# Decoder layer: decayed attention, softmax cross-attention, layer norms and feed-forward matmul

A Trainium2 kernel in raw Bass, and a series of changes to it. Each change is traced through the code, then its result is given.

The kernel runs five hand-written engine programs, ordered by explicit semaphores, over 2048 tokens held as 16 tiles of 128. The attention part handles the tokens in two halves and the heads in eight groups, splits the fp32 operands of its projections into a high and a low float32r part, and accumulates products in PSUM banks. Its last steps already start the cross-attention of the first two tiles. A second part then loops over `PAIRS` = 16 tiles: the tensor engine transposes probabilities and multiplies, the scalar engine does the exponentials and the high copies, and the vector engine does the row maxima, the low parts and the additions. Each PSUM bank passes between engines through counts such as `turned`, `xn3_hi_ready` and `out_ready`.

## The inputs

The reference program's inputs, by name, type and shape:

~~~text
x: float32 [32, 64, 512]
ctx_4096: float32 [32, 64, 512]
L0_attn_qkv_w: float32 [12288, 512]
L0_attn_out_w: float32 [512, 4096]
L0_attn_gate_w: float32 [4096, 512]
L0_attn_norm_w: float32 [4096]
L0_xattn_Wq: float32 [64, 64]
L0_xattn_bq: float32 [64]
L0_xattn_Wk: float32 [64, 64]
L0_xattn_bk: float32 [64]
L0_xattn_Wv: float32 [64, 64]
L0_xattn_bv: float32 [64]
L0_ffn_identity: float32 [512, 512]
~~~

## The kernel

This version passes the check below. Parts that the changes do not touch are left out, as marked.

~~~python
from collections import namedtuple
from contextlib import ExitStack
import numpy as np
import concourse.bass as bass
from concourse import mybir
from concourse.alu_op_type import AluOpType as ALU
ACT = mybir.ActivationFunctionType
AX = mybir.AxisListType
F32 = mybir.dt.float32
F32R = mybir.dt.float32r
P = 128
B, SEQ, D = 32, 64, 512
TOKENS = B * SEQ
TILES = TOKENS // P
CH = D // P
HEADS, HD = 32, 128
HG = 2
QUADS = HEADS // (2 * HG)
TB = 4
BT = TOKENS // TB
TT = BT // P
HT = 2 * TT
EPS = 1e-5
SHIFT = 16
LAYER_IDX, N_LAYERS = 1, 32
# ... lines 26 to 35 left out
class Cross:
# ... lines 37 to 73 left out
    def load_x(self, sp, n):
        sp.dma_start(self.xr[:, n * TT:(n + 1) * TT], self.x_t[n]).then_inc(self.x_back[n], 16)
# ... lines 76 to 89 left out
    def q_high(self, act, t, at):
        act.wait_ge(self.S["qk_mm"], t + 1)
        self.nc.scalar.activation(self.q_hi[:, t % 2], self.bank[:, at], ACT.Identity,
                                  bias=self.bias[:, 0:1]).then_inc(self.S["q_hi_ready"], 1)
    def k_high(self, act, t, at):
        act.wait_ge(self.S["qk_mm"], t + 1)
        self.nc.scalar.activation(self.k_hi[:, t % 2], self.bank[:, at], ACT.Identity,
                                  bias=self.bias[:, 1:2]).then_inc(self.S["k_hi_ready"], 1)
    def exps(self, act, t, j, i, at):
        act.wait_ge(self.S["max_ready"], t * CH + (j + 1))
        self.nc.scalar.activation(self.prob[t % 2][:, i, j], self.bank[:, at], ACT.Exp,
                                  bias=self.minus_max[:, t % 2, j, i:i + 1],
                                  accum_out=self.row_sum[:, t % 2, j, i:i + 1]).then_inc(self.S["exp_ready"], 1)
    def normed(self, act, n, i, t, dst):
        act.wait_ge(self.S[f"ln{n}_rstd"], t + 1)
        self.nc.scalar.activation(dst, self.x1[:, t], ACT.Identity, bias=self.shift[:, i:i + 1],
                                  scale=self.rstd[:, i:i + 1]).then_inc(self.S[f"xn{n}_ready"], 1)
    def mean_squares(self, dve, half, at):
        tiles = slice(half * HT, (half + 1) * HT)
        dve.wait_ge(self.S["summed"], half + 1)
        self.nc.vector.tensor_scalar(self.ms[:, tiles], self.bank[:, at, tiles], 1.0 / (HEADS * HD), EPS, ALU.mult,
                                     ALU.add).then_inc(self.S["ms_ready"], 1)
    def row_max(self, dve, t, j, pair):
        dve.wait_ge(self.S["s_mm"], t * CH + (j + 1))
        a, b = range(8)[pair]
        if b == a + 1:
            m = self.nc.vector.tensor_reduce(self.minus_max[:, t % 2, j], self.bank[:, pair], AX.X, ALU.max, negate=True)
        else:
            for i in range(2):
                m = self.nc.vector.tensor_reduce(self.minus_max[:, t % 2, j, i:i + 1], self.bank[:, (a, b)[i]], AX.X,
                                                 ALU.max, negate=True)
        m.then_inc(self.S["max_ready"], 1)
    def q_low(self, dve, t, at):
        dve.wait_ge(self.S["q_hi_ready"], t + 1)
        self.nc.vector.scalar_tensor_tensor(out=self.q_lo[:, t % 2], in0=self.bank[:, at], scalar=self.bias[:, 0:1],
                                            in1=self.q_hi[:, t % 2].bitcast(F32), op0=ALU.add, op1=ALU.subtract)\
            .then_inc(self.S["q_ready"], 1)
    def k_low(self, dve, t, at):
        dve.wait_ge(self.S["k_hi_ready"], t + 1)
        self.nc.vector.scalar_tensor_tensor(out=self.k_lo[:, t % 2], in0=self.bank[:, at], scalar=self.bias[:, 1:2],
                                            in1=self.k_hi[:, t % 2].bitcast(F32), op0=ALU.add, op1=ALU.subtract)\
            .then_inc(self.S["k_ready"], 1)
    def inverse(self, dve, t):
        dve.wait_ge(self.S["exp_ready"], 2 * CH * (t + 1))
        self.nc.vector.reciprocal(self.row_inv[:, t % 2], self.row_sum[:, t % 2]).then_inc(self.S["inv_ready"], 1)
    def make_x1(self, dve, t):
# ... lines 136 to 142 left out
        dve.wait_ge(self.S["x1_ready"], t + 1)
    def layernorm(self, dve, n, i, t):
        self.nc.vector.bn_stats(self.stats[:, i], self.x1[:, t]).then_inc(self.S[f"ln{n}_stats"], 1)
        dve.wait_ge(self.S[f"ln{n}_stats"], t + 1)
        self.nc.vector.bn_aggr(self.mv[:, i], self.stats[:, i]).then_inc(self.S[f"ln{n}_var"], 1)
    def keep_values(self, dve, t, at):
        dve.wait_ge(self.S["v_mm"], t + 1)
        self.nc.vector.tensor_copy(self.v[:, t % 2], self.bank[:, at].rearrange("p (c n) -> p c n", c=CH))\
            .then_inc(self.S["v_ready"], 1)
    def project_qk(self, pe, t, at_q, at_k):
        pe.wait_ge(self.ctx_landed[t % 2], 48 * (t // 2 + 1))
        for r in range(2):
            rows, other = slice(r * SEQ, (r + 1) * SEQ), slice((1 - r) * SEQ, (2 - r) * SEQ)
            self.nc.tensor.matmul(self.bank[rows, at_q], self.wq[rows, rows], self.ctx[rows, t % 2], start=True,
                                  stop=True)
            m = self.nc.tensor.matmul(self.bank[other, at_k], self.wk[rows, rows], self.crossed[rows, t % 2],
                                      start=True, stop=True)
        m.then_inc(self.S["qk_mm"], 1)
    def scores(self, pe, t, j, pair):
        if j == 0:
            pe.wait_ge(self.S["q_ready"], t + 1)
            pe.wait_ge(self.S["k_ready"], t + 1)
        for n, (a, b) in enumerate(((self.q_hi, self.k_hi), (self.q_lo, self.k_hi), (self.q_hi, self.k_lo))):
            for i in range(2):
                s = slice(i * SEQ, (i + 1) * SEQ)
                m = self.nc.tensor.matmul(self.bank[:, range(8)[pair][i]], a[s, t % 2, j * P:(j + 1) * P],
                                          b[s, t % 2], start=(n == 0), stop=(n == 2))
        m.then_inc(self.S["s_mm"], 1)
    def values(self, pe, t, at):
        pe.wait_ge(self.S["xn2_ready"], t + 1)
        for c in range(CH):
            s = slice(c * P, (c + 1) * P)
            m = self.nc.tensor.matmul(self.bank[:, at, s], self.xn2[:, s], self.wv[:, :], start=True, stop=True)
        m.then_inc(self.S["v_mm"], 1)
def decoder_layer(nc, x, ctx_in, w_pairs, w_out, norm_w, decay, ident_in, wq_in, wk_in, wv_in, bq_in, bk_in,
                  bv_in, eye_in, out):
    with ExitStack() as both:
        def sb(stack, name, shape, dt=F32):
            return stack.enter_context(nc.sbuf_tensor(name, shape, dt))
        def sem(name):
            return both.enter_context(nc.semaphore(name))
        bank = both.enter_context(nc.psum_tensor("bank", [P, 8, 512], F32))
# ... lines 185 to 216 left out
def attention(nc, sb, sem, bank, attn_acc, sq_acc, ident, ones, cross, x, w_pairs, w_out, norm_w, decay, ident_in):
    with ExitStack() as own:
        x_hi = sb(own, "x_hi", [P, 7, 2, BT], F32R)
        x_lo = sb(own, "x_lo", [P, 7, 2, BT], F32R)
        def weights(name, room=0):
            return sb(own, name, [P, 14 * P + room], F32R)
        def from_column(tensor, first):
            return tensor[:, first:first + 14 * P].rearrange("p (r n) -> p r n", r=7)
        wb_hi, wb_lo = weights("w_hi_b"), weights("w_lo_b", SHIFT)
# ... lines 226 to 237 left out
        wo_lo = sb(own, "wo_lo", [P, HG, D], F32R)
        gate = sb(own, "gate", [P, HG, 2, BT])
        y_hi = sb(own, "y_hi", [P, HG, BT], F32R)
        y_lo = sb(own, "y_lo", [P, HG, BT], F32R)
        sq = sb(own, "sq", [P, 2, HG, BT])
        wa_hi = weights("w_hi_a", SHIFT)
        w_hi = [from_column(t, 0) for t in (wa_hi, wb_hi, wc_hi)]
        w_lo = [from_column(t, 0) for t in (wa_lo, wb_lo, wc_lo)]
        v_hi = from_column(wa_hi, SHIFT), w_hi[1]
        v_lo = w_lo[0], from_column(wb_lo, SHIFT)
        minus_half, spare_sums = cross.minus_half, cross.spare
        A11, A12, A22, S3, S1, S2, S4 = range(7)
        B11, B21, B22, T1, T2, T3, T4N = range(7)
        CHAIN, SECOND, THIRD = 2, 3, 4
        PRODUCTS = ((A11, B11, CHAIN, "first"), (A12, B21, SECOND, "only"), (S2, T2, CHAIN, "more"),
# ... lines 253 to 255 left out
        SILU = {VA: 0, VB: 1, QK0: 2, QK1: 3, QK2: 4, QK3: 5}
        LAST = QUADS - 1
# ... lines 258 to 265 left out
        hi_a, hi_b, hi_c, hi_o = (sem(n) for n in ("hi_a", "hi_b", "hi_c", "hi_o"))
        w_a, w_b, w_c, w_o = (sem(n) for n in ("w_a", "w_b", "w_c", "w_o"))
        stats_done, var_ready, eps_added, rstd_ready = (sem(n) for n in ("stats_done", "var_ready", "eps_added",
                                                                         "rstd_ready"))
        xn_ready, t_made, x_turned, x_hi_ready, x_ready = (sem(n) for n in ("xn_ready", "t_made", "x_turned",
                                                                            "x_hi_ready", "x_ready"))
        p_mm, snapped, c_added, c_sig = (sem(n) for n in ("p_mm", "snapped", "c_added", "c_sig"))
        silu_ready, c22_ready = sem("silu_ready"), sem("c22_ready")
        s_mm, scores_ready, pv_mm = (sem(n) for n in ("s_mm", "scores_ready", "pv_mm"))
        sq_made, sq_added = sem("sq_made"), sem("sq_added")
        y_made, y_hi_ready, y_ready = (sem(n) for n in ("y_made", "y_hi_ready", "y_ready"))
        out_mm, out_added = sem("out_mm"), sem("out_added")
        x_t = x.rearrange("b s d -> (b s) d").rearrange("(t p) d -> t p d", p=P)
        x_rest = x.rearrange("b s d -> (b s) d").rearrange("(k t p) d -> k p t d", t=HT, p=P)
        def at(d, n):
            return type(d) is int and d == n
        def count(half, d, per, more):
            return d * per + (half * QUADS * per + more)
        def normed(half, p):
            return [attn_acc[:, half * HT + p + TT * row, c * 2 * P:(c + 1) * 2 * P] for row in range(2) for c in range(2)]
# ... lines 286 to 289 left out
        def piece(half, p, r):
            b11, b21, b12, b22 = normed(half, p)
            t1, t2, t3, t4n = summed(p)
            return ((b11, b21), (b22, t1), (t2, t3), (t4n,))[r]
        def whole(*tiles):
            return tuple((p, r) for p in tiles for r in range(4))
        WITH_VALUES = whole(2)[:3], whole(2)[3:] + whole(3)[:2], whole(3)[2:]
        def x_part(tensor, r, p):
            return tensor[:, 2 * r:min(2 * r + 2, 7), :, p * P:(p + 1) * P]
        def turned_part(half, p, r):
            n = 2 if r < 3 else 1
            return bank[:, turn_bank(half, p, r), 0:n * 2 * P].rearrange("p (b c n) -> p b c n", b=n, c=2)
        def turn_bank(half, p, r):
            if half == 1 and p >= 2:
                return (0, 1, 7)[(4 * (p - 2) + r) % 3]
            return ((0, 1, 5, 6), (CHAIN, SECOND, THIRD, 7))[half][r]
        def out_bank(i):
            return (0, 1, 0, 1, 0, 1, 5, 6)[i]
# ... lines 308 to 323 left out
        def sync(sp):
            def load(raw, src, landed):
                sp.dma_start(raw[:, 0:4], src.rearrange("p (r n) -> p r n", r=4)).then_inc(landed, 16)
            sp.dma_start(ident[:, :], ident_in).then_inc(const_landed, 16)
            for p in range(TT):
                for t in (p, p + TT):
# ... lines 330 to 387 left out
        def gpsimd(pool):
# ... lines 389 to 391 left out
            def inv_roots(cols, n, nth):
                pool.wait_ge(var_ready, n)
                nc.gpsimd.tensor_scalar(rstd[:, cols], mv[:, cols, 1], EPS, None, ALU.add).then_inc(eps_added, 1)
                pool.wait_ge(eps_added, nth)
                nc.gpsimd.tensor_tensor(rstd[:, cols], rstd[:, cols], minus_half[:, cols],
                                        ALU.pow).then_inc(rstd_ready, 1)
            def token_sums(half, p):
# ... lines 399 to 402 left out
                if half == 1 and p >= 2:
                    pool.wait_ge(s_mm, count(0, LAST, 4, 4))
                nc.gpsimd.tensor_tensor(t1, b12, b11, ALU.subtract).then_inc(t_made, 1)
                nc.gpsimd.tensor_tensor(t3, b22, b12, ALU.subtract).then_inc(t_made, 1)
                pool.wait_ge(t_made, n + 1)
                nc.gpsimd.tensor_tensor(t2, b22, t1, ALU.subtract).then_inc(t_made, 1)
                pool.wait_ge(t_made, n + 3)
                nc.gpsimd.tensor_tensor(t4n, b21, t2, ALU.subtract).then_inc(t_made, 1)
            def mix(raw, done, n):
                nc.gpsimd.tensor_tensor(raw[:, S1], raw[:, S3], raw[:, A22], ALU.add).then_inc(done, 1)
# ... lines 413 to 493 left out
        def scalar(act):
# ... lines 495 to 522 left out
            def cut_out(half, d, s):
                last = s == 1 and half == 1 and at(d, LAST)
                act.wait_ge(raw1_landed, count(half, d, 80, 16 * ((3, 6)[s] - last)))
                if s or before(half, d):
                    act.wait_ge(out_mm, count(half, d, 16, 8 * s))
                for h in range(HG):
                    i = nc.scalar.activation(wo_hi[:, h], raw1[:, 2 * h:2 * h + 2].rearrange("p r n -> p (r n)"),
                                             ACT.Copy, scale=normw[:, bass.ds(d * 2 * HG + (s * HG + h), 1)])
                i.then_inc(hi_o, 1)
            def snapshot(half, d, call, dst, nth):
                act.wait_ge(p_mm, count(half, d, 56, 7 * call + (1, 3, 4)[nth]))
                nc.scalar.activation(dst, shaped(call, bank[:, (CHAIN, CHAIN, THIRD)[nth]]),
                                     ACT.Copy).then_inc(snapped, 1)
            def project(half, d, call, first_gap=None, second_gap=None, third_gap=None):
                snapshot(half, d, call, result(call, 0, 0), 0)
# ... lines 538 to 562 left out
            def project_gate(half, d, call, first_gap):
# ... lines 564 to 574 left out
                nc.scalar.activation(gate[:, 1, 0], bank[:, CHAIN], ACT.Sigmoid).then_inc(c_sig, 1)
            def square(half, d, s, b):
                if b == 0:
                    act.wait_ge(c22_ready, count(half, d, 6, (4, 6)[s]))
                if s or before(half, d):
                    act.wait_ge(sq_added, count(half, d, 8, 4 * s + 2 * b - 2))
                for top in range(2):
                    act.wait_ge(pv_mm, count(half, d, 8, 4 * s + 2 * b + top + 1))
                    nc.scalar.activation(by_tokens(sq[:, b], top), y_part(b, top), ACT.Square).then_inc(sq_made, 1)
            def y_high(half, d, s, b):
                if b == 1:
                    act.wait_ge(out_mm, count(half, d, 16, 8 * s + TT))
                for top in range(2):
                    act.wait_ge(y_made, count(half, d, 8, 4 * s + 2 * b + top + 1))
                    nc.scalar.activation(by_tokens(y_hi, top), y_part(b, top), ACT.Copy).then_inc(y_hi_ready, 1)
            def turned_hi(half, pieces):
                for p, r in pieces:
                    act.wait_ge(x_turned, (half * TT + p) * 4 + r + 1)
                    nc.scalar.activation(x_part(x_hi, r, p), turned_part(half, p, r), ACT.Copy).then_inc(x_hi_ready, 1)
            def weighted(half, d, s):
                square(half, d, s, 0)
                y_high(half, d, s, 0)
                square(half, d, s, 1)
            def body(half, d):
# ... lines 599 to 624 left out
                        cut_va(*following, part)
                    for part in range(2):
                        cut_vb(*following, part)
                project_gate(half, d, G23, lambda: cut_out(half, d, 1))
                if not following:
                    cross.normed(act, 2, 0, 0, cross.xn2)
                square(half, d, 1, 0)
                y_high(half, d, 1, 0)
                if half == 0 and at(d, LAST):
                    turned_hi(1, whole(0, 1))
                square(half, d, 1, 1)
                if not following:
                    cross.k_high(act, 0, 7)
                    cross.q_high(act, 0, 4)
                    for j in range(CH):
                        for i in range(2):
                            cross.exps(act, 0, j, i, range(8)[early_pair[j % 2]][i])
                        if j == 0:
                            y_high(half, d, 1, 1)
                    act.wait_ge(cross.S["v_mm"], 1)
                    cross.normed(act, 2, 0, 1, cross.xn2)
                    cross.k_high(act, 1, 3)
                    cross.q_high(act, 1, 2)
            for raw, call, landed in ((raw1, VA, raw1_landed), (raw0, VB, raw0_landed)):
                act.dma_start(raw[:, 0:4], w_pairs[0, call].rearrange("p (r n) -> p r n", r=4)).then_inc(landed, 16)
            act.wait_ge(consts_set, 2)
            nc.scalar.activation(sigmoid_set[:, :], ones[:, 0:1], ACT.Sigmoid)
            for part in range(2):
                cut_va(0, 0, part)
# ... lines 654 to 662 left out
        def vector(dve):
            def cut(lo, hi, raw, part, done):
                s = slice(0, 4) if part == 0 else slice(4, 7)
                nc.vector.tensor_tensor(lo[:, s], raw[:, s], hi[:, s].bitcast(F32), ALU.subtract).then_inc(done, 1)
            def cut_a(half, d, nth, part):
                dve.wait_ge(hi_a, count(half, d, 6, 2 * nth + part + 1))
# ... lines 669 to 675 left out
            def cut_out(half, d, s):
                dve.wait_ge(hi_o, count(half, d, 2, s + 1))
                for h in range(HG):
                    i = nc.vector.scalar_tensor_tensor(
                        out=wo_lo[:, h], in0=raw1[:, 2 * h:2 * h + 2].rearrange("p r n -> p (r n)"),
                        scalar=normw[:, bass.ds(d * 2 * HG + (s * HG + h), 1)], in1=wo_hi[:, h].bitcast(F32),
                        op0=ALU.mult, op1=ALU.subtract)
                i.then_inc(w_o, 1)
            def add_snapshot(half, d, call, dst, src, nth):
                dve.wait_ge(p_mm, count(half, d, 56, 7 * call + (2, 5, 6)[nth]))
                dve.wait_ge(snapped, count(half, d, 24, 3 * call + (1, 3, 2)[nth]))
                nc.vector.tensor_tensor(dst, shaped(call, bank[:, (SECOND, CHAIN, THIRD)[nth]]), src,
                                        ALU.add).then_inc(c_added, 1)
            def silu(half, d, call, i, k, at_bank, nth):
                dve.wait_ge(c_sig, count(half, d, 32, 4 * call + nth))
# ... lines 691 to 703 left out
            def project_gate(half, d, call, between):
                add_snapshot(half, d, call, gate[:, 0, 0], gate[:, 0, 0], 0)
                between()
                add_snapshot(half, d, call, gate[:, 1, 1], gate[:, 1, 1], 1)
                add_snapshot(half, d, call, gate[:, 0, 1], gate[:, 0, 1], 2)
            def decay_scores(half, d, s, h):
# ... lines 710 to 712 left out
                nc.vector.tensor_tensor(scores[:, h], bank[:, 7].rearrange("p (t n) -> p t n", t=HT),
                                        decays[:, h, None, :].broadcast_to([P, HT, SEQ]),
                                        ALU.mult).then_inc(scores_ready, 1)
            def gated(half, d, s, b):
                dve.wait_ge(c_sig, count(half, d, 32, 4 * (G01, G23)[s] + 4))
                for top in range(2):
                    dve.wait_ge(sq_made, count(half, d, 8, 4 * s + 2 * b + top + 1))
                    y = y_part(b, top)
                    nc.vector.tensor_tensor(y, y, by_tokens(gate[:, :, b], top), ALU.mult).then_inc(y_made, 1)
            def y_low(half, d, s, b):
                for top in range(2):
                    dve.wait_ge(y_hi_ready, count(half, d, 8, 4 * s + 2 * b + top + 1))
                    nc.vector.tensor_tensor(by_tokens(y_lo, top), y_part(b, top), by_tokens(y_hi, top).bitcast(F32),
                                            ALU.subtract).then_inc(y_ready, 1)
            def weighted(half, d, s):
                gated(half, d, s, 0)
                y_low(half, d, s, 0)
                gated(half, d, s, 1)
            def add_out(half, d, s, i):
                dve.wait_ge(out_mm, count(half, d, 16, 8 * s + i + 1))
                acc = attn_acc[:, half * HT + i]
                if at(d, 0) and s == 0:
                    nc.vector.tensor_copy(acc, bank[:, out_bank(i)]).then_inc(out_added, 1)
                else:
                    nc.vector.tensor_tensor(acc, acc, bank[:, out_bank(i)], ALU.add)\
                        .then_inc(out_added, 1)
            def statistics(half, tiles, n):
                for t in tiles:
                    if half == 0:
                        dve.wait_ge(x_tile_landed[t], 16)
                    nc.vector.bn_stats(stats[:, t], attn_acc[:, half * HT + t]).then_inc(stats_done, 1)
                for i, t in enumerate(tiles):
                    dve.wait_ge(stats_done, n + i + 1)
                    nc.vector.bn_aggr(mv[:, t], stats[:, t]).then_inc(var_ready, 1)
            def normalise(half, p):
                dve.wait_ge(rstd_ready, p + 1 if half == 0 else TT + 1)
                for t in (p, p + TT):
                    nc.vector.tensor_scalar(attn_acc[:, half * HT + t], attn_acc[:, half * HT + t],
                                            mv[:, t, 0:1], rstd[:, t:t + 1], ALU.subtract,
                                            ALU.mult).then_inc(xn_ready, 1)
            def turned_lo(half, pieces):
                for p, r in pieces:
                    dve.wait_ge(x_hi_ready, (half * TT + p) * 4 + r + 1)
                    nc.vector.tensor_tensor(x_part(x_lo, r, p), turned_part(half, p, r),
                                            x_part(x_hi, r, p).bitcast(F32), ALU.subtract).then_inc(x_ready, 1)
            def body(half, d):
                previous, following = before(half, d), after(half, d)
# ... lines 760 to 824 left out
                decay_scores(half, d, 1, 1)
                if before_turning:
                    normalise(1, 2)
                project_gate(half, d, G23, lambda: cut_out(half, d, 1))
                if before_turning:
                    normalise(1, 3)
                gated(half, d, 1, 0)
                y_low(half, d, 1, 0)
                if before_turning:
                    turned_lo(1, whole(0, 1))
                    for i in range(2):
                        add_out(half, d, 1, i)
                gated(half, d, 1, 1)
                if not following:
                    cross.k_low(dve, 0, 7)
                    cross.q_low(dve, 0, 4)
                    cross.keep_values(dve, 0, 2)
                    for i in range(2):
                        add_out(half, d, 1, i)
                    cross.row_max(dve, 0, 0, early_pair[0])
                    for i in range(2, TT):
                        add_out(half, d, 1, i)
                    y_low(half, d, 1, 1)
                    cross.row_max(dve, 0, 1, early_pair[1])
                    cross.row_max(dve, 0, 2, early_pair[0])
                    cross.make_x1(dve, 1)
                    dve.wait_ge(cross.S["xn2_ready"], 1)
                    cross.layernorm(dve, 2, 0, 1)
                    for i in range(TT, TT + 2):
                        add_out(half, d, 1, i)
                    cross.row_max(dve, 0, 3, early_pair[1])
                    for i in range(TT + 2, HT):
                        add_out(half, d, 1, i)
                    cross.k_low(dve, 1, 3)
                    cross.q_low(dve, 1, 2)
                    cross.inverse(dve, 0)
                    cross.mean_squares(dve, 1, 0)
            statistics(0, (0, TT), 0)
            statistics(0, (1, 1 + TT), 2)
            normalise(0, 0)
            for part in range(2):
                cut_a(0, 0, 0, part)
            normalise(0, 1)
# ... lines 868 to 879 left out
        def tensor(pe):
# ... lines 881 to 898 left out
                                         skip_group_check=True)
                        i = nc.tensor.matmul(bank[:, to], w_lo[w][:, a, s], x_hi[:, b, c], start=False,
                                             stop=part in ("last", "only") and c == 1, skip_group_check=True)
                    i.then_inc(p_mm, 1)
            def project_v(half, d, call):
                for n, (a, b, to, part) in enumerate(PRODUCTS):
                    if call == VA and at(d, 0) and n in ((1, 3, 5) if half else (2, 4, 6)):
                        turn(half, WITH_VALUES[(n - 1) // 2])
                    ready_for(half, d, call, n)
                    for j in range(2):
                        p = (0, 2)[call] + j
                        s = slice(p * P, (p + 1) * P)
                        dst = bank[:, to, j * 2 * P:(j + 1) * 2 * P]
                        for c in range(2):
# ... lines 913 to 942 left out
            def project_out(half, d, s, i):
# ... lines 944 to 949 left out
                k.then_inc(out_mm, 1)
            def turn(half, pieces):
                for p, r in pieces:
                    n = half * TT + p
                    if r == 0:
                        pe.wait_ge(xn_ready, 2 * n + 2)
                    else:
                        pe.wait_ge(t_made, 4 * n + (1, 3, 4)[r - 1])
                    order = 4 * (p - 2) + r
                    if half == 1 and p >= 2 and order >= 3:
                        pe.wait_ge(x_ready, 4 * n + r - 2)
                    elif half == 1 and p >= 2 and order < 2:
                        pe.wait_ge(out_added, count(0, LAST, 16, 9 + order))
                    elif p:
                        pe.wait_ge(x_ready, 4 * n - 3 + (r if half == 0 or p < 2 else 3))
                    for j, block in enumerate(piece(half, p, r)):
                        for c in range(2):
                            to = (2 * j + c) * P
                            k = nc.tensor.transpose(bank[:, turn_bank(half, p, r), to:to + P],
                                                    block[:, c * P:(c + 1) * P], ident[:, :])
                    k.then_inc(x_turned, 1)
# ... lines 971 to 976 left out
            def rest_out(half, d, s, tiles):
                for i in tiles:
                    if i == 0:
                        pe.wait_ge(w_o, count(half, d, 2, s + 1))
                        pe.wait_ge(y_ready, count(half, d, 8, 4 * s + 2))
                    if i == TT:
                        pe.wait_ge(y_ready, count(half, d, 8, 4 * s + 4))
                    if 2 <= i < 6:
                        pe.wait_ge(out_added, count(half, d, 16, 8 * s + i - 1))
                    project_out(half, d, s, i)
            def values(half, d):
                previous = before(half, d)
                turning = half == 1 and at(d, 0)
# ... lines 990 to 1005 left out
            def rest(half, d):
# ... lines 1007 to 1055 left out
                    rest_out(half, d, 1, (1,))
                if not following:
                    pe.wait_ge(cross.S["consts_landed"], 16 * 6)
                    pe.wait_ge(c_added, count(half, d, 24, 24))
                    pe.wait_ge(c_sig, count(half, d, 32, 32))
                    cross.project_qk(pe, 0, 4, 7)
                    cross.values(pe, 0, 2)
                    rest_out(half, d, 1, (0, 1))
                    pe.wait_ge(cross.S["v_ready"], 1)
                    cross.scores(pe, 0, 0, early_pair[0])
                    rest_out(half, d, 1, (2, 3))
                    cross.scores(pe, 0, 1, early_pair[1])
                    pe.wait_ge(cross.S["exp_ready"], 2)
                    cross.scores(pe, 0, 2, early_pair[0])
                    rest_out(half, d, 1, (4, 5))
                    pe.wait_ge(cross.S["exp_ready"], 4)
                    cross.scores(pe, 0, 3, early_pair[1])
                    rest_out(half, d, 1, (6, 7))
                    pe.wait_ge(cross.S["exp_ready"], 6)
                    cross.project_qk(pe, 1, 2, 3)
                    pe.wait_ge(out_added, count(half, d, 16, 14))
                    sums(1, 0)
                    pe.wait_ge(out_added, 2 * QUADS * 16)
            pe.wait_ge(const_landed, 16)
            turn(0, whole(0, 1))
            for half in range(2):
                values(half, 0)
                rest(half, 0)
# ... lines 1084 to 1089 left out
def cross_and_ffn(nc, sb, sem, bank, x1, ident, cross, out):
    with ExitStack() as own:
# ... lines 1092 to 1100 left out
            xn3_turned xn3_hi_ready xn3_lo_ready ffn_mm out_ready stored""".split()
        S = {n: sem("c_" + n) for n in names} | cross.S
        out_t = out.rearrange("b s d -> (b s) d").rearrange("(t p) d -> t p d", p=P)
        PAIRS = TILES
        KEYS, PT, OUT, MISC = 3, 4, 6, 7
        FIRST, SECOND = slice(0, 2), slice(2, 4)
        def last_turned(n):
            return bank[:, (MISC, 0)[n], 0:2 * P].rearrange("p (c n) -> p c n", c=2)
        def sync(sp):
            for t in range(PAIRS):
                if t + 2 < PAIRS:
                    sp.wait_ge(S["qk_mm"], t + 1)
                    cross.load_ctx(sp, t + 2)
                if t >= 2:
                    sp.wait_ge(S["out_ready"], t - 1)
                    sp.dma_start(out_t[t - 2], x1[:, t - 2]).then_inc(S["stored"], 16)
            for t in range(PAIRS - 2, PAIRS):
                sp.wait_ge(S["out_ready"], t + 1)
                sp.dma_start(out_t[t], x1[:, t]).then_inc(S["stored"], 16)
            sp.wait_ge(S["stored"], 16 * PAIRS)
        def gpsimd(pool):
# ... lines 1122 to 1128 left out
        def scalar(act):
            def keep_turned(t, c):
                act.wait_ge(S["turned"], t * CH + (c + 1))
                nc.scalar.activation(probT[:, c, 0], bank[:, PT], ACT.Copy).then_inc(S["probT_a_ready"], 1)
            def keep_scale(t):
                act.wait_ge(S["scale_mm"], t + 1)
                nc.scalar.activation(scale[:, :], bank[:, MISC], ACT.Copy).then_inc(S["scale_ready"], 1)
            def xn3_high(t):
                act.wait_ge(S["xn3_turned"], t + 1)
                nc.scalar.activation(xn3_hi[:, :, :], bank[:, MISC].rearrange("p (c n) -> p c n", c=CH),
                                     ACT.Copy).then_inc(S["xn3_hi_ready"], 1)
            def eye_high(c):
                act.wait_ge(S["eye_landed"], 16)
                nc.scalar.activation(eye_hi[:, c], eye[:, c], ACT.Copy).then_inc(S["eye_hi_cut"], 1)
            for c in range(CH):
                eye_high(c)
            for t in range(PAIRS):
# ... lines 1146 to 1158 left out
                keep_turned(t, 2)
                if t + 1 < PAIRS:
                    cross.exps(act, t + 1, 1, 1, 3)
                    cross.exps(act, t + 1, 2, 0, 0)
                if t:
                    xn3_high(t - 1)
                keep_turned(t, 3)
                if t + 1 < PAIRS:
                    cross.exps(act, t + 1, 2, 1, 1)
                if t + 1 < PAIRS:
                    cross.exps(act, t + 1, 3, 0, 2)
                    cross.exps(act, t + 1, 3, 1, 3)
                if t + 2 < PAIRS:
                    act.wait_ge(S["v_mm"], t + 2)
                    cross.normed(act, 2, 0, t + 2, xn2)
            cross.normed(act, 3, 1, PAIRS - 1, xn3[:, :])
            for n in range(2):
                act.wait_ge(S["xn3_turned"], PAIRS + n)
                nc.scalar.activation(xn3_hi[:, 2 * n:2 * n + 2], last_turned(n), ACT.Copy).then_inc(S["xn3_hi_ready"], 1)
        def vector(dve):
            def keep_turned(t, c):
                dve.wait_ge(S["turned"], t * CH + (c + 1))
                nc.vector.tensor_copy(probT[:, c, 1], bank[:, PT + 1]).then_inc(S["probT_b_ready"], 1)
            def add_cross(t):
                dve.wait_ge(S["pv_mm"], t + 1)
# ... lines 1184 to 1190 left out
                dve.wait_ge(S["x2_ready"], t + 1)
            def xn3_low(t):
                dve.wait_ge(S["xn3_hi_ready"], t + 1)
                nc.vector.tensor_tensor(xn3_lo[:, :, :], bank[:, MISC].rearrange("p (c n) -> p c n", c=CH),
                                        xn3_hi[:, :, :].bitcast(F32), ALU.subtract)\
                    .then_inc(S["xn3_lo_ready"], 1)
            def add_ffn(t):
                dve.wait_ge(S["ffn_mm"], t + 1)
                nc.vector.tensor_tensor(x1[:, t], x1[:, t], bank[:, MISC], ALU.add).then_inc(S["out_ready"], 1)
            def eye_low(c):
                dve.wait_ge(S["eye_hi_cut"], c + 1)
                nc.vector.tensor_tensor(eye_lo[:, c], eye[:, c], eye_hi[:, c].bitcast(F32),
                                        ALU.subtract).then_inc(S["eye_cut"], 1)
            for c in range(0, 2):
                eye_low(c)
            for t in range(PAIRS):
                keep_turned(t, 0)
                if t + 2 < PAIRS:
                    cross.k_low(dve, t + 2, KEYS)
                    cross.q_low(dve, t + 2, MISC)
                keep_turned(t, 1)
# ... lines 1212 to 1214 left out
                if t + 2 < PAIRS:
                    cross.make_x1(dve, t + 2)
                    dve.wait_ge(S["xn2_ready"], t + 2)
                    cross.layernorm(dve, 2, 0, t + 2)
                keep_turned(t, 2)
# ... lines 1220 to 1222 left out
                if t + 1 < PAIRS:
                    cross.keep_values(dve, t + 1, MISC)
                    cross.row_max(dve, t + 1, 2, FIRST)
                keep_turned(t, 3)
                if t:
                    xn3_low(t - 1)
                if t + 1 < PAIRS:
                    cross.row_max(dve, t + 1, 3, SECOND)
                if t:
                    dve.wait_ge(S["xn3_ready"], t)
                add_cross(t)
                cross.layernorm(dve, 3, 1, t)
                if t + 1 < PAIRS:
                    cross.inverse(dve, t + 1)
                if t:
                    add_ffn(t - 1)
            for n in range(2):
                dve.wait_ge(S["xn3_hi_ready"], PAIRS + n)
                nc.vector.tensor_tensor(xn3_lo[:, 2 * n:2 * n + 2], last_turned(n),
                                        xn3_hi[:, 2 * n:2 * n + 2].bitcast(F32),
                                        ALU.subtract).then_inc(S["xn3_lo_ready"], 1)
            dve.wait_ge(S["ffn_mm"], PAIRS)
            nc.vector.tensor_tensor(x1[:, PAIRS - 1], x1[:, PAIRS - 1], bank[:, OUT],
                                    ALU.add).then_inc(S["out_ready"], 1)
        def tensor(pe):
            def turn(t, c):
                if c == 0:
                    pe.wait_ge(S["exp_ready"], 2 * CH * (t + 1))
                if t or c:
                    pe.wait_ge(S["probT_a_ready"], t * CH + c)
                    pe.wait_ge(S["probT_b_ready"], t * CH + c)
                for i in range(2):
                    for j in range(CH):
                        m = nc.tensor.transpose(bank[:, PT + i, j * P:(j + 1) * P],
                                                prob[t % 2][:, i, j, c * P:(c + 1) * P], ident[:, :])
                m.then_inc(S["turned"], 1)
            def weigh(t, c):
                if c == 0:
                    pe.wait_ge(S["v_ready"], t + 1)
                    if t:
                        pe.wait_ge(S["scaled"], t)
# ... lines 1264 to 1271 left out
            def spread_scale(t):
# ... lines 1273 to 1278 left out
                m.then_inc(S["scale_mm"], 1)
            def turn_xn3(t):
                pe.wait_ge(S["xn3_ready"], t + 1)
                for c in range(CH):
                    s = slice(c * P, (c + 1) * P)
                    m = nc.tensor.transpose(bank[:, MISC, s], xn3[:, s], ident[:, :])
                m.then_inc(S["xn3_turned"], 1)
            def ffn(t):
                if t == 0:
                    pe.wait_ge(S["eye_cut"], CH)
                pe.wait_ge(S["xn3_lo_ready"], t + 1)
                for c in range(CH):
                    nc.tensor.matmul(bank[:, MISC], xn3_hi[:, c], eye_hi[:, c], start=(c == 0), stop=False)
                    nc.tensor.matmul(bank[:, MISC], xn3_hi[:, c], eye_lo[:, c], start=False, stop=False)
                    m = nc.tensor.matmul(bank[:, MISC], xn3_lo[:, c], eye_hi[:, c], start=False,
                                         stop=(c == CH - 1))
                m.then_inc(S["ffn_mm"], 1)
            for t in range(PAIRS):
                turn(t, 0)
                if t + 2 < PAIRS:
                    if t >= 2:
                        pe.wait_ge(S["out_ready"], t - 1)
                    elif t == 0:
                        pe.wait_ge(S["k_ready"], 2)
# ... lines 1303 to 1312 left out
                elif t >= 2:
                    pe.wait_ge(S["out_ready"], t - 1)
                spread_scale(t)
                weigh(t, 0)
# ... lines 1317 to 1327 left out
                if t:
                    if t + 1 < PAIRS:
                        pe.wait_ge(S["v_ready"], t + 2)
                    turn_xn3(t - 1)
                turn(t, 3)
                weigh(t, 2)
                weigh(t, 3)
                if t:
                    ffn(t - 1)
            pe.wait_ge(S["out_ready"], PAIRS - 1)
            pe.wait_ge(S["xn3_ready"], PAIRS)
            for n in range(2):
                for c in range(2):
                    m = nc.tensor.transpose(last_turned(n)[:, c], xn3[:, (2 * n + c) * P:(2 * n + c + 1) * P],
                                            ident[:, :])
                m.then_inc(S["xn3_turned"], 1)
            for c in range(CH):
                if c % 2 == 0:
                    pe.wait_ge(S["xn3_lo_ready"], PAIRS + c // 2)
                nc.tensor.matmul(bank[:, OUT], xn3_hi[:, c], eye_hi[:, c], start=(c == 0), stop=False)
                nc.tensor.matmul(bank[:, OUT], xn3_hi[:, c], eye_lo[:, c], start=False, stop=False)
                m = nc.tensor.matmul(bank[:, OUT], xn3_lo[:, c], eye_hi[:, c], start=False, stop=(c == CH - 1))
            m.then_inc(S["ffn_mm"], 1)
        return Programs(sync, gpsimd, scalar, vector, tensor)
def kernel(x, ctx_4096, L0_attn_qkv_w, L0_attn_out_w, L0_attn_gate_w, L0_attn_norm_w, L0_xattn_Wq, L0_xattn_bq,
           L0_xattn_Wk, L0_xattn_bk, L0_xattn_Wv, L0_xattn_bv, L0_ffn_identity):
    import concourse.bacc as bacc
    from concourse.bass_utils import run_bass_kernel_spmd
    def blocks(w):
        return np.stack([w[:, :, 0, 0], w[:, :, 0, 1], w[:, :, 1, 1], w[:, :, 1, 0]], axis=2).reshape(QUADS, P, 8 * P)
    def pairs(w):
        w = w.reshape(QUADS, 2, HD, 2, 2, P).transpose(0, 5, 1, 3, 4, 2).reshape(QUADS, P, 2, 2, 2 * P)
        return blocks(w)
    def values(w):
        w = w.reshape(QUADS, 2, 2 * HD, 2, 2, P).transpose(4, 0, 5, 1, 3, 2)
        return [blocks(w[c]) for c in range(2)]
# ... lines 1364 to 1381 left out
    column = lambda b: np.ascontiguousarray(np.tile(np.asarray(b), 2)[:, None])
# ... lines 1383 to 1388 left out
    args = {n: nc.dram_tensor(n, a.shape, mybir.dt.from_np(a.dtype), kind="ExternalInput").ap()
            for n, a in arrays.items()}
    out = nc.dram_tensor("out", (B, SEQ, D), F32, kind="ExternalOutput").ap()
# ... lines 1392 to 1395 left out
~~~

## The check

Each version is built for the chip and then run in the instruction-level simulator with its race detector on. The run must end, and the outputs must be finite and agree with the reference within bounds. A version can fail by a data race (a PSUM bank conflict among them), a semaphore race, a deadlock, NaN or inf, wrong values, a read of memory that it has not written, or a refusal by the build. The simulator fills memory that was never written with NaN and refuses most reads of bytes that still belong to an earlier tile.

## Change 1, to the kernel above

~~~diff
--- before.py
+++ after.py
@@ -1162,6 +1162,9 @@
                     cross.exps(act, t + 1, 2, 0, 0)
                 if t:
                     xn3_high(t - 1)
+                else:
+                    for c in range(2, CH):
+                        eye_high(c)
                 keep_turned(t, 3)
                 if t + 1 < PAIRS:
                     cross.exps(act, t + 1, 2, 1, 1)
@@ -1172,9 +1175,7 @@
                     act.wait_ge(S["v_mm"], t + 2)
                     cross.normed(act, 2, 0, t + 2, xn2)
             cross.normed(act, 3, 1, PAIRS - 1, xn3[:, :])
-            for n in range(2):
-                act.wait_ge(S["xn3_turned"], PAIRS + n)
-                nc.scalar.activation(xn3_hi[:, 2 * n:2 * n + 2], last_turned(n), ACT.Copy).then_inc(S["xn3_hi_ready"], 1)
+            xn3_high(PAIRS - 1)
         def vector(dve):
             def keep_turned(t, c):
                 dve.wait_ge(S["turned"], t * CH + (c + 1))
~~~

On the scalar engine this adds `eye_high` calls for slices 2 and 3 in the first pass of the `PAIRS` loop and replaces the two closing half-tile copies with `xn3_high(PAIRS - 1)`. Two things are to be checked: whether every write of `eye_hi` is ordered against the `eye_low` reads of it, and whether `xn3_hi_ready` reaches each count that the vector engine's closing loop waits for.

The opening loop `for c in range(CH):` already writes all four slices of `eye_hi`, so the new calls write slices 2 and 3 a second time with the same values. The printed `eye_low` calls read slices 0 and 1. The new calls stand behind `cross.exps(act, t + 1, 2, 0, 0)`, which at t = 0 waits for `max_ready` 7. They therefore follow `cross.row_max(dve, t + 1, 2, FIRST)` and all that is queued before it on the vector engine.

`xn3_high(t - 1)` runs for t = 1 to 15, giving 15 increments of `xn3_hi_ready`; the closing `xn3_high(PAIRS - 1)` makes 16. The vector engine's closing loop waits for `PAIRS + n`: 16, then 17. Its second subtract never starts, so `xn3_lo_ready` stays at 16. The tensor engine at c = 2 needs 17, so the sixteenth `ffn_mm` and `out_ready` never come, and the last store waits forever.

`xn3_high` also copies blocks 2 and 3 from bank `MISC`, although `last_turned(1)` puts them in bank 0. Those wrong values would show only in outputs compared after the end, which the deadlock prevents.

Verdict: it deadlocks.

Result: the version deadlocked.

~~~text
DeadlockException: Deadlock detected!
simulate(): machine quiescent with 19 timeline(s) still parked — deadlock:
  The program has branches, so an instruction said to be still to come may never run.
  Core 0: DVE is stuck at I-6631 (TensorTensor, kernel.py:1242): c_xn3_hi_ready (Sem196) is 16 and must be >= 17. Everything found on this core that adds to it has run; ACT I-3858 (Activation, kernel.py:1138) is the last in program order.
  Core 0: ACT is stuck at I-13864 (EventSemaphore, just after ke
~~~

## Change 2, to the kernel above

~~~diff
--- before.py
+++ after.py
@@ -1104,8 +1104,6 @@
         PAIRS = TILES
         KEYS, PT, OUT, MISC = 3, 4, 6, 7
         FIRST, SECOND = slice(0, 2), slice(2, 4)
-        def last_turned(n):
-            return bank[:, (MISC, 0)[n], 0:2 * P].rearrange("p (c n) -> p c n", c=2)
         def sync(sp):
             for t in range(PAIRS):
                 if t + 2 < PAIRS:
@@ -1172,9 +1170,10 @@
                     act.wait_ge(S["v_mm"], t + 2)
                     cross.normed(act, 2, 0, t + 2, xn2)
             cross.normed(act, 3, 1, PAIRS - 1, xn3[:, :])
-            for n in range(2):
-                act.wait_ge(S["xn3_turned"], PAIRS + n)
-                nc.scalar.activation(xn3_hi[:, 2 * n:2 * n + 2], last_turned(n), ACT.Copy).then_inc(S["xn3_hi_ready"], 1)
+            act.wait_ge(S["xn3_turned"], PAIRS)
+            for c in range(CH):
+                nc.scalar.activation(xn3_hi[:, c], bank[:, MISC, c * P:(c + 1) * P],
+                                     ACT.Copy).then_inc(S["xn3_hi_ready"], 1)
         def vector(dve):
             def keep_turned(t, c):
                 dve.wait_ge(S["turned"], t * CH + (c + 1))
@@ -1236,10 +1235,9 @@
                     cross.inverse(dve, t + 1)
                 if t:
                     add_ffn(t - 1)
-            for n in range(2):
-                dve.wait_ge(S["xn3_hi_ready"], PAIRS + n)
-                nc.vector.tensor_tensor(xn3_lo[:, 2 * n:2 * n + 2], last_turned(n),
-                                        xn3_hi[:, 2 * n:2 * n + 2].bitcast(F32),
+            for c in range(CH):
+                dve.wait_ge(S["xn3_hi_ready"], PAIRS + c)
+                nc.vector.tensor_tensor(xn3_lo[:, c], bank[:, MISC, c * P:(c + 1) * P], xn3_hi[:, c].bitcast(F32),
                                         ALU.subtract).then_inc(S["xn3_lo_ready"], 1)
             dve.wait_ge(S["ffn_mm"], PAIRS)
             nc.vector.tensor_tensor(x1[:, PAIRS - 1], x1[:, PAIRS - 1], bank[:, OUT],
@@ -1335,15 +1333,9 @@
                 if t:
                     ffn(t - 1)
             pe.wait_ge(S["out_ready"], PAIRS - 1)
-            pe.wait_ge(S["xn3_ready"], PAIRS)
-            for n in range(2):
-                for c in range(2):
-                    m = nc.tensor.transpose(last_turned(n)[:, c], xn3[:, (2 * n + c) * P:(2 * n + c + 1) * P],
-                                            ident[:, :])
-                m.then_inc(S["xn3_turned"], 1)
+            turn_xn3(PAIRS - 1)
             for c in range(CH):
-                if c % 2 == 0:
-                    pe.wait_ge(S["xn3_lo_ready"], PAIRS + c // 2)
+                pe.wait_ge(S["xn3_lo_ready"], PAIRS + c)
                 nc.tensor.matmul(bank[:, OUT], xn3_hi[:, c], eye_hi[:, c], start=(c == 0), stop=False)
                 nc.tensor.matmul(bank[:, OUT], xn3_hi[:, c], eye_lo[:, c], start=False, stop=False)
                 m = nc.tensor.matmul(bank[:, OUT], xn3_lo[:, c], eye_hi[:, c], start=False, stop=(c == CH - 1))
~~~

This turns the last `xn3` tile through `turn_xn3` into bank `MISC` alone and splits it into `xn3_hi` and `xn3_lo` one 128-column block at a time. Two things are to be checked: whether the scalar and vector engines' reads of bank `MISC` are kept apart as the check requires, and whether the `xn3_hi_ready` and `xn3_lo_ready` counts match the block that each wait guards.

`turn_xn3(PAIRS - 1)` puts all four 128-column blocks into bank `MISC`, which is bank 7, and raises `xn3_turned` to 16. The scalar engine waits for that once and then issues four copies, each reading one block of bank 7 on all 128 partitions, with no wait between them. Copy 0 raises `xn3_hi_ready` to 16. That releases the vector engine's subtract for c = 0, which also reads bank 7, while scalar copies 1, 2 and 3 may not have finished. The wait for `PAIRS + c` covers copies up to c; nothing orders the later copies against this subtract.

The Trainium skill's PSUM page says that two engines on one bank and quadrant at once collide, reads against reads and disjoint columns included, and that colliding reads mostly return wrong data. The hazard is therefore real on the chip.

The counts do match. The loop leaves `xn3_hi_ready` and `xn3_lo_ready` at 15, block c raises each to 16 + c, and both waits ask for `PAIRS + c`. They guard `xn3_hi` and `xn3_lo`, not the bank, so the version has a data race.

Verdict: it fails with a data race.

Result: the version failed with a data race.

~~~text
PsumBankConflict: PSUM bank conflict (core 0): DVE READ(bank) and the earlier Activation READ(bank) both use PSUM bank 7, partitions 0-31, and nothing orders them: the earlier instruction is Activation instruction #1802 and engine DVE is only synchronized with Activation instructions through #1799. Two engines may not access one 2048-byte PSUM bank within the same 32-partition quadrant at the same time, reads included and whether or not their bytes overlap (here partitions 0-127 on Activation and 0-127 on DVE): the bank is one single-ported RAM per partition and the hardware does not arbitrate. On trn2 the NEFF runs to completion and NRT reports TRAINIUM_NC_ERROR_TYPE_PSUM_COLLISION (NRT_EXEC_COMPLETED_WITH_ERR, code 1004), a colliding read can return corrupted data and a colliding Activation or DVE write is mostly dropped; measured for every pairing of a PE write, an Activation read or write and a DVE read or write in one block, clean across quadrants and across banks. Order the two with a semaphore wait, or put them on different banks. (neuron-cc's scheduler fences such pairs, in a pass concourse does not run; Tile serializes the accesses to each PSUM bank.)
[cut]
~~~

## Change 3, to the kernel above

~~~diff
--- before.py
+++ after.py
@@ -1201,8 +1201,6 @@
                 dve.wait_ge(S["eye_hi_cut"], c + 1)
                 nc.vector.tensor_tensor(eye_lo[:, c], eye[:, c], eye_hi[:, c].bitcast(F32),
                                         ALU.subtract).then_inc(S["eye_cut"], 1)
-            for c in range(0, 2):
-                eye_low(c)
             for t in range(PAIRS):
                 keep_turned(t, 0)
                 if t + 2 < PAIRS:
@@ -1226,6 +1224,9 @@
                 keep_turned(t, 3)
                 if t:
                     xn3_low(t - 1)
+                else:
+                    for c in range(0, 2):
+                        eye_low(c)
                 if t + 1 < PAIRS:
                     cross.row_max(dve, t + 1, 3, SECOND)
                 if t:
~~~

This moves `eye_low(0)` and `eye_low(1)` on the vector engine from before the `PAIRS` loop to its first pass, after `keep_turned(0, 3)`. Two things are to be checked: whether `eye_cut` reaches `CH` only once all four slices of `eye_lo` are written, and whether everything the vector engine waits for ahead of the moved calls can arrive without `eye_cut`.

Each `eye_low(c)` adds one to `eye_cut` on the very subtract that writes slice c. The moved calls sit under `else`, so they run once each, at t = 0, and the total is unchanged. The tensor engine's `ffn(0)` waits for `eye_cut` at `CH` = 4 and also for `xn3_lo_ready` 1. The latter comes from `xn3_low(0)` in the vector engine's pass t = 1, behind both moved calls on a queue that the Trainium skill's PSUM page calls strict FIFO. Slices 0 and 1 are thus written before `ffn(0)` reads them.

The moved calls wait only for `eye_hi_cut` 1 and 2, which the scalar engine supplies before its `PAIRS` loop. The printed wait on `eye_cut` is in `ffn(0)`, at the end of the tensor engine's pass t = 1. That pass opens with `turn(1, 0)`, which needs `exp_ready` 16. The last two of those need `max_ready` 8, from `cross.row_max(dve, t + 1, 3, SECOND)`, which stands right behind the moved calls. The tensor engine therefore meets the `eye_cut` wait only after the vector engine has passed them, and no circle forms.

Verdict: it passes the check.

Result: the version passed the check.
